# Decoder block: rotary causal self-attention, cross-attention, LoRA projection, layer norms

A Trainium2 kernel in raw Bass, and a series of changes to it. Each change is traced through the code, then its result is given.

The kernel runs four phases, `self_attention`, `between`, `cross_attention` and `finish`, each a block with one instruction stream per engine. Most matrix operands are split into a high and a low part, and the main products sum the three terms listed in `PARTS`. In the attention phases the tensor, scalar and vector engines walk the same schedule list in each loop trip: the tensor engine fills PSUM, the scalar engine takes the exp and most high parts, and the vector and GpSimd engines take maxima, masks, low parts and normalisation. Two-slot buffers such as `pf` and `pr` carry the steps. Inside a block, order between engines, and between most dependent instructions of one engine, comes from counted semaphores, with the helper `Sem.at` turning a loop trip and an index into a threshold.

## The inputs

The reference program's inputs, by name, type and shape:

~~~text
x: float32 [4, 256, 512]
ctx_4096: float32 [4, 1601, 512]
L0_attn_w_qkv: float32 [512, 6144]
L0_attn_w_o: float32 [4096, 512]
L0_xattn_Wq: float32 [1536, 512]
L0_xattn_Wk: float32 [384, 512]
L0_xattn_Wv: float32 [384, 512]
L0_xattn_Wo: float32 [512, 1536]
L0_ffn_lora_A: float32 [8, 16, 512]
L0_ffn_lora_B: float32 [8, 512, 16]
L0_ffn_W: float32 [512, 512]
L0_ffn_bias: float32 [512]
L0_ffn_lora_weights: float32 [8]
~~~

## The kernel

This version passes the check below. Parts that the changes do not touch are left out, as marked.

~~~python
from contextlib import ExitStack
import concourse.bass as bass
import numpy as np
from concourse import mybir
F32 = mybir.dt.float32
F32R = mybir.dt.float32r
ALU = mybir.AluOpType
ACT = mybir.ActivationFunctionType
X = mybir.AxisListType.X
P = 128
BANK = 512
HI, LO = 0, 1
PARTS = ((HI, HI), (HI, LO), (LO, HI))
NEG = -1e30
B, T, D = 4, 256, 512
TOK = B * T
C = D // P
TILES = TOK // P
EPS = 1e-5
KVH, GRP, HD = 8, 4, 128
NHALF, HALF = 2, 512
SCALE_A = HD ** -0.5
FEAT_A = (GRP + 2) * HD
CTX, KV2, G2, HD2 = 1601, 4, 4, 96
H2 = KV2 * G2
CTXP = CTX + 1
S2 = CTXP + T
SCALE_B = HD2 ** -0.5
# ... lines 29 to 31 left out
ROWB = HD2
def f(ap):
    return ap.bitcast(F32)
class Sem:
    def __init__(self, nc, stack, name, per=0, start=0):
        self.sem, self.per, self.start = stack.enter_context(nc.semaphore(name)), per, start
    def at(self, g, k):
        return g * self.per + (k + self.start)
TILE_V, TILE_K = GRP + 1, GRP
ROPED = (TILE_K, *range(GRP))
UNITS = 2 * B
# ... lines 43 to 63 left out
RINGED = ("proj", "vtr", "max", "row", "wo")
def self_attention(nc, x_t, x_rows, w_qkv, w_o, cos_t, sin_t, mask, eye, acc):
# ... lines 66 to 70 left out
    NR = len(ROPED)
    with ExitStack() as st:
        def sb(name, shape, dt=F32):
            return st.enter_context(nc.sbuf_tensor(name, shape, dt))
        def sem(name, per=0, start=0):
            return Sem(nc, st, name, per, start)
# ... lines 77 to 85 left out
        roped = sb("a_roped", [P, 2, HALF])
        qk = sb("a_qk", [P, 2, GRP + 1, HALF], F32R)
        vt = sb("a_vt", [P, HALF])
        v = sb("a_v", [P, 2, 4, HD], F32R)
        neg = sb("a_neg", [P, B, GRP, 2])
        negr = sb("a_negr", [P, B, GRP, 2], F32R)
        junk = sb("a_junk", [P, 2, T])
        row = sb("a_row", [1, 2, 2, HALF], F32R)
        pf = sb("a_pf", [P, 2, 3 * T])
        pr = sb("a_pr", [P, 2, 2, 3 * T], F32R)
        rsum = sb("a_rsum", [P, HALF])
        yf = sb("a_yf", [P, 2, HALF])
        y = sb("a_y", [P, 2, 2, GRP, T], F32R)
        ring = [st.enter_context(nc.psum_tensor(f"a_ring{i}", [P, BANK], F32)) for i in range(2)]
        ps_s = [st.enter_context(nc.psum_tensor(f"a_s{i}", [P, 2 * BANK], F32)) for i in range(2)]
        ps_o = st.enter_context(nc.psum_tensor("a_o", [P, BANK], F32))
        ps_l = st.enter_context(nc.psum_tensor("a_l", [P, BANK], F32))
# ... lines 103 to 115 left out
        row_made = sem("a_row_made", 2 * B)
        s_made, exp_done, masked = sem("a_s_made", UNITS), sem("a_exp_done", UNITS, 2), sem("a_masked", 2 * UNITS)
        p_hi, p_lo, pv_done = sem("a_p_hi", UNITS), sem("a_p_lo", UNITS, 2), sem("a_pv_done", UNITS)
        r_made, y_made = sem("a_r_made", UNITS), sem("a_y_made", UNITS, 1)
        y_hi, y_lo = sem("a_y_hi", UNITS), sem("a_y_lo", UNITS, 2)
        acc_done = sem("a_acc_done", 2 * B, 2)
        held = sem("a_held")
        blk = st.enter_context(nc.Block())
        def loop(e, body):
            with e.Fori(0, KVH - 1) as g:
                body(g, False)
            body(KVH - 1, True)
        def left(step, g):
# ... lines 129 to 145 left out
        def _(sp):
            for c in range(C):
                sp.dma_start(x_stage(c), x_t[:, c, :]).then_inc(x_in.sem, 16)
            sp.dma_start(raw[:], w_qkv[0]).then_inc(w_in.sem, 16)
            for dst, src in ((cos, cos_t), (sin, sin_t), (msk, mask), (idf, eye), (acc, x_rows)):
                sp.dma_start(dst[:], src).then_inc(consts_in.sem, 16)
            sp.wait_ge(w_hi.sem, w_hi.at(0, C))
            sp.wait_ge(w_lo.sem, w_lo.at(0, C))
            sp.dma_start(raw[:, :, 0:D], w_o[0]).then_inc(wo_in.sem, 16)
            for g in range(1, KVH):
                sp.wait_ge(wo_hi.sem, wo_hi.at(g, 0))
                sp.wait_ge(wo_lo.sem, wo_lo.at(g, 0))
                sp.dma_start(raw[:], w_qkv[g]).then_inc(w_in.sem, 16)
                sp.wait_ge(w_hi.sem, w_hi.at(g, C))
                sp.wait_ge(w_lo.sem, w_lo.at(g, C))
                sp.dma_start(raw[:, :, 0:D], w_o[g]).then_inc(wo_in.sem, 16)
# ... lines 162 to 321 left out
        def _(dve):
# ... lines 323 to 325 left out
            dve.sem_inc(rope_sum.sem, 2)
            dve.memset(f(ones[:]), 1.0).then_inc(const_made.sem, 1)
            dve.wait_ge(consts_in.sem, 80)
            dve.tensor_copy(idr[:], idf[:]).then_inc(const_made.sem, 1)
            def rope_end(g, r):
                n, j = divmod(r, NR)
# ... lines 332 to 337 left out
            def body(g, last):
                for step in sched:
# ... lines 340 to 343 left out
                    if kind == "proj" and arg[1] != TILE_V:
                        r = arg[0] * NR + ROPED.index(arg[1])
                        dve.wait_ge(was_swapped.sem, was_swapped.at(g, r + 1))
                        dve.wait_ge(rope_lo.sem, rope_lo.at(g, r - 1))
                        dve.tensor_tensor(roped[:, r % 2, :], bank[:], cos[:], ALU.mult).then_inc(was_cos.sem, 1)
                        if r % NR:
                            rope_end(g, r - 1)
# ... lines 351 to 353 left out
                        dve.wait_ge(v_hi.sem, v_hi.at(g, arg[0] + 1))
                        dve.tensor_tensor(v[:, LO].rearrange("p t d -> p (t d)"), bank[:],
                                          f(v[:, HI].rearrange("p t d -> p (t d)")), ALU.subtract)\
                           .then_inc(v_lo.sem, 1)
                    elif kind == "max":
                        b, h = arg
                        for qt in range(2):
                            if qt == 0:
                                dve.wait_ge(full.sem, full.at(g, k + 1))
                                dve.sem_inc(held.sem, 1)
                            dve.tensor_tensor_reduce(junk[:, qt, :], bank[:, qt * T:(qt + 1) * T], msk[:, qt, :], 1.0, NEG,
                                                     ALU.add, ALU.max, neg[:, b, h, qt:qt + 1]).then_inc(mx_made.sem, 1)
                        dve.wait_ge(mx_made.sem, mx_made.at(g, 2 * (b * GRP + h) + 2))
                        if h == GRP - 1:
                            dve.tensor_scalar(negr[:, b, :, :], neg[:, b, :, :], -1.0, None, ALU.mult)\
                               .then_inc(neg_made.sem, 1)
                    elif kind == "scores":
                        u = arg[0]
                        dve.wait_ge(p_hi.sem, p_hi.at(g, u + 1))
                        dve.tensor_tensor(pr[:, u % 2, LO, :], pf[:, u % 2, :], f(pr[:, u % 2, HI, :]), ALU.subtract)\
                           .then_inc(p_lo.sem, 1)
                    elif kind == "pv":
                        u = arg[0]
                        b, hp = u // 2, u % 2
                        dve.wait_ge(pv_done.sem, pv_done.at(g, u + 1))
                        dve.reciprocal(rsum[:], ps_l[:]).then_inc(r_made.sem, 1)
                        dve.wait_ge(r_made.sem, r_made.at(g, u + 1))
# ... lines 381 to 385 left out
                    elif kind == "wo":
                        b, tt = arg
                        dve.wait_ge(full.sem, full.at(g, k + 1))
                        dve.tensor_tensor(acc[:, 2 * b + tt, :], bank[:], acc[:, 2 * b + tt, :], ALU.add)\
                           .then_inc(acc_done.sem, 1)
# ... lines 391 to 393 left out
        def _(pool):
            pool.sem_inc(rope_lo.sem, 2)
            pool.sem_inc(y_lo.sem, 2)
            for c in range(C):
                pool.wait_ge(x_hi.sem, c + 1)
                pool.tensor_tensor(xt[:, LO, c, :], x_stage(c), f(xt[:, HI, c, :]), ALU.subtract).then_inc(x_lo.sem, 1)
            def split_w(g, c):
                pool.wait_ge(w_hi.sem, w_hi.at(g, c + 1))
                pool.tensor_tensor(w[:, LO, c, :], raw[:, c, :], f(w[:, HI, c, :]), ALU.subtract).then_inc(w_lo.sem, 1)
            for c in range(C):
                split_w(0, c)
# ... lines 405 to 408 left out
            def body(g, last):
                for step in sched:
# ... lines 411 to 422 left out
                            rope_low(g, r - 1)
                        if r % NR == NR - 1:
                            rope_low(g, r)
                    elif kind == "scores":
                        u = arg[0]
                        pool.wait_ge(exp_done.sem, exp_done.at(g, u + 1))
                        pool.sem_inc(held.sem, 1)
                        for i, blocks in enumerate((pf[:, u % 2, 0:2 * T].rearrange("p (h q) -> p h q", h=2)[:, :, 0:P],
                                                    pf[:, u % 2, 2 * T:3 * T].rearrange("p (h q) -> p h q", h=2))):
                            pool.affine_select(out=blocks, in_=blocks, pattern=[[0, 2], [1, P]], compare_op=ALU.is_ge,
                                               fill=0.0, base=0, channel_multiplier=-1).then_inc(masked.sem, 1)
                        if u >= 4 and not last:
                            split_w(g + 1, u - 4)
                    elif kind == "pv":
# ... lines 437 to 439 left out
                        pool.tensor_tensor(y[:, b % 2, LO, 2 * hp:2 * hp + 2, :].rearrange("p h q -> p (h q)"),
                                           yf[:, u % 2, :],
                                           f(y[:, b % 2, HI, 2 * hp:2 * hp + 2, :].rearrange("p h q -> p (h q)")),
                                           ALU.subtract).then_inc(y_lo.sem, 1)
            loop(pool, body)
def between(nc, eye, wq, acc, x1_dram, x1t_dram, q_dram):
    with ExitStack() as st:
        def sb(name, shape, dt=F32):
            return st.enter_context(nc.sbuf_tensor(name, shape, dt))
        def sem(name, start=0):
            return Sem(nc, st, name, 0, start).sem
# ... lines 451 to 458 left out
        ps_t = [st.enter_context(nc.psum_tensor(f"m_t{i}", [P, BANK], F32)) for i in range(2)]
        ps_q = [st.enter_context(nc.psum_tensor(f"m_q{i}", [P, BANK], F32)) for i in range(4)]
# ... lines 461 to 471 left out
        def _(sp):
            sp.dma_start(idf[:], eye).then_inc(eye_in, 16)
            for c in range(C):
                sp.dma_start(wraw[:, c, :], wq[:, c, :]).then_inc(w_in, 16)
            sp.wait_ge(x1_done, TILES)
            sp.dma_start(x1_dram, acc[:]).then_inc(out, 16)
            sp.wait_ge(xt_f, TILES)
            sp.dma_start(x1t_dram, x1t[:]).then_inc(out, 16)
            for k, (h, n) in enumerate(steps):
                sp.wait_ge(q_hi, k + 1)
                sp.wait_ge(q_lo, k + 1)
                for b in range(2):
                    sp.dma_start(q_dram[2 * n + b, h // G2, :, :, h % G2, :], f(q[:, k % 4, :, b * T:(b + 1) * T]))\
                      .then_inc(q_out[k % 4], 16)
            for i in range(4):
                sp.wait_ge(q_out[i], 32 * (len(steps) // 4))
            sp.wait_ge(out, 32)
        @blk.tensor
        def _(pe):
            pe.wait_ge(eye_in, 16)
            for t in range(TILES):
                pe.wait_ge(x1_done, t + 1)
                if t >= 2:
                    pe.wait_ge(xt_f, t - 1)
                for c in range(C):
                    mm = pe.transpose(ps_t[t % 2][:, c * P:(c + 1) * P], acc[:, t, c * P:(c + 1) * P], idf[:])
                mm.then_inc(turned, 1)
            pe.wait_ge(w_hi, C)
            pe.wait_ge(w_lo, C)
            pe.wait_ge(xt_hi, TILES)
            pe.wait_ge(xt_lo, TILES)
            for k, (h, n) in enumerate(steps):
                if k >= 4:
                    pe.wait_ge(q_lo, k - 3)
                i = 0
                for c in range(C):
                    for a, m in PARTS:
                        mm = pe.matmul(ps_q[k % 4][0:HD2, :], w[:, a, c, h * HD2:(h + 1) * HD2],
                                       xt[:, m, c, n * HALF:(n + 1) * HALF], start=i == 0, stop=i == 3 * C - 1)
                        i += 1
                mm.then_inc(q_full, 1)
        @blk.scalar
        def _(act):
            act.wait_ge(eps_done, 1)
            act.activation(std[:], mv[:, :, 1], ACT.Sqrt).then_inc(std_done, 1)
            for c in range(C):
                act.wait_ge(w_in, 16 * C)
                act.activation(w[:, HI, c, :], wraw[:, c, :], ACT.Copy).then_inc(w_hi, 1)
            for t in range(TILES):
                act.wait_ge(turned, t + 1)
                act.activation(x1t[:, :, t * P:(t + 1) * P], ps_t[t % 2][:].rearrange("p (c t) -> p c t", c=C), ACT.Copy)\
                   .then_inc(xt_f, 1)
            for k, (h, n) in enumerate(steps):
                act.wait_ge(q_full, k + 1)
                if k >= 4:
                    act.wait_ge(q_out[k % 4], 32 * (k // 4))
                act.activation(q[:, k % 4, HI, :], ps_q[k % 4][0:HD2, :], ACT.Copy).then_inc(q_hi, 1)
        @blk.vector
        def _(dve):
            for t in range(TILES):
                dve.bn_stats(stats[:, t, :], acc[:, t, :]).then_inc(stat_done, 1)
            for t in range(TILES):
                dve.wait_ge(stat_done, t + 1)
                dve.bn_aggr(mv[:, t, :], stats[:, t, :]).then_inc(mean_done, 1)
            dve.wait_ge(mean_done, TILES)
            dve.tensor_scalar(mv[:, :, 1], mv[:, :, 1], EPS, None, ALU.add).then_inc(eps_done, 1)
            dve.wait_ge(std_done, 1)
            dve.reciprocal(rstd[:], std[:]).then_inc(rstd_done, 1)
            dve.wait_ge(rstd_done, 1)
            for t in range(TILES):
                dve.tensor_scalar(acc[:, t, :], acc[:, t, :], mv[:, t, 0:1], rstd[:, t:t + 1], ALU.subtract, ALU.mult)\
                   .then_inc(x1_done, 1)
            for t in range(TILES):
                at = slice(t * P, (t + 1) * P)
                dve.wait_ge(xt_f, t + 1)
                dve.tensor_copy(xt[:, HI, :, at], x1t[:, :, at]).then_inc(xt_hi, 1)
                dve.wait_ge(xt_hi, t + 1)
                dve.tensor_tensor(xt[:, LO, :, at], x1t[:, :, at], f(xt[:, HI, :, at]), ALU.subtract).then_inc(xt_lo, 1)
            for k, (h, n) in enumerate(steps):
                dve.wait_ge(q_hi, k + 1)
                dve.tensor_tensor(q[:, k % 4, LO, :], ps_q[k % 4][0:HD2, :], f(q[:, k % 4, HI, :]), ALU.subtract)\
                   .then_inc(q_lo, 1)
        @blk.gpsimd
        def _(pool):
            for c in range(C):
                pool.wait_ge(w_hi, c + 1)
                pool.tensor_tensor(w[:, LO, c, :], wraw[:, c, :], f(w[:, HI, c, :]), ALU.subtract).then_inc(w_lo, 1)
CH = 256
CHUNKS = [(i * CH, CH) for i in range(6)] + [(6 * CH, S2 - 6 * CH)]
CHMAX = CHUNKS[-1][1]
TILES_OF_CHUNK = [[2 * i, 2 * i + 1] for i in range(6)] + [[14, 12, 13]]
GROUPS = 2 * KV2
PAIRS = (NT2 + 1) // 2
STEPS = GROUPS * PAIRS
MAXW = ((0, 2 * BANK), (2 * BANK, S2 - 2 * BANK))
# ... lines 567 to 571 left out
def schedule_b():
# ... lines 573 to 580 left out
    s += maxes + [("row", 0)]
    for k in range(STEPS):
        g, j = divmod(k, PAIRS)
        more = g + 1 < GROUPS
        if more and j == 0:
            s += [("max", g + 1, 0)]
        s += [("scores", k)]
        if more and j == PAIRS - 1:
            s += [("row", g + 1)]
        if k >= 2:
            s += [("pv", k - 2)]
        if more and j < PAIRS - 1:
            s += [("max", g + 1, j + 1)]
        if g and j == 3:
            s += [("sums", g - 1)]
        if g and j == 4:
            s += [("spread", g - 1)]
    return s + [("split", STEPS - 1), ("pv", STEPS - 2), ("pv", STEPS - 1), ("sums", GROUPS - 1), ("spread", GROUPS - 1)]
def cross_attention(nc, ctx_t, wk, wv, eye, x1t_dram, q_dram, y_dram):
    sched = schedule_b()
    proj = projections()
    NP = len(proj)
    NCH = len(CHUNKS)
    with ExitStack() as st:
        def sb(name, shape, dt=F32):
            return st.enter_context(nc.sbuf_tensor(name, shape, dt))
        def sem(name, per=0, start=0):
            return Sem(nc, st, name, per, start)
# ... lines 609 to 623 left out
        ps_s = [st.enter_context(nc.psum_tensor(f"b_s{i}", [P, 2 * BANK], F32)) for i in range(2)]
        ps_m = st.enter_context(nc.psum_tensor("b_m", [P, 2 * BANK], F32))
        ps_o = st.enter_context(nc.psum_tensor("b_o_ps", [P, BANK], F32))
        ps_x = st.enter_context(nc.psum_tensor("b_x", [P, BANK], F32))
# ... lines 628 to 634 left out
        neg_made, row_full, row_made = sem("b_neg_made", GROUPS), sem("b_row_full", GROUPS), sem("b_row_made", GROUPS)
        s_made, exp_done = sem("b_s_made", STEPS, 40), sem("b_exp_done", STEPS, 2)
        p_hi, p_lo, pv_done = sem("b_p_hi", STEPS), sem("b_p_lo", STEPS, 2), sem("b_pv_done", STEPS)
        o_out, sums, recips, spread = sem("b_o_out", GROUPS, 1), sem("b_sums", GROUPS), sem("b_recips", GROUPS), sem("b_spread", GROUPS)
        y_made, y_hi, y_lo = sem("b_y_made", GROUPS, 1), sem("b_y_hi", GROUPS), sem("b_y_lo", GROUPS, 1)
        y_out = sem("b_y_out", 16 * GROUPS, 16)
        held = sem("b_held")
        blk = st.enter_context(nc.Block())
        def bank_of(k):
            s = ps_s[(k % 4) // 2]
            return s[:, (k % 2) * BANK:(k % 2 + 1) * BANK]
        def keys_of(k):
            j = k % PAIRS
            return [(i, 2 * j + i) for i in range(2) if 2 * j + i < NT2]
        def shape_of(k):
            tiles = keys_of(k)
            return KT2[tiles[-1][1]][1], BANK * len(tiles)
        def w_stage(c):
            n = KV2 * HD2
            return pf[:].rearrange("p a b -> p (a b)")[:, c * n:(c + 1) * n]
        def high_part(act, b, k):
            rows, n = shape_of(k)
            act.wait_ge(exp_done.sem, exp_done.at(b, k + 1))
            if k >= 2:
                act.wait_ge(pv_done.sem, pv_done.at(b, k - 1))
            act.activation(pr[0:rows, k % 2, HI, 0:n], pf[0:rows, k % 2, 0:n], ACT.Copy).then_inc(p_hi.sem, 1)
        def low_part(dve, b, k):
            rows, n = shape_of(k)
            dve.wait_ge(p_hi.sem, p_hi.at(b, k + 1))
            dve.tensor_tensor(pr[0:rows, k % 2, LO, 0:n], pf[0:rows, k % 2, 0:n], f(pr[0:rows, k % 2, HI, 0:n]),
                              ALU.subtract).then_inc(p_lo.sem, 1)
        def split_hidden(act, b, j):
            n = CHUNKS[j][1]
            act.wait_ge(h_in.sem, h_in.at(b, 16 * (j + 1) + (16 if j == NCH - 1 else 0)))
            if j >= 2:
                act.wait_ge(full.sem, full.at(b, max(k for k, p in enumerate(proj) if p[1] == j - 2) + 1))
            act.activation(hid[:, j % 2, HI, :, 0:n], hraw[:, :, 0:n], ACT.Copy).then_inc(h_hi.sem, 1)
        @blk.sync
        def _(sp):
            sp.dma_start(idf[:], eye).then_inc(eye_in.sem, 16)
            for i, src in enumerate((wk, wv)):
                if i:
                    sp.wait_ge(w_lo.sem, C)
                sp.dma_start(pf[:].rearrange("p a b -> p (a b)")[:, 0:C * KV2 * HD2], src).then_inc(w_in.sem, 16)
            for b in range(B):
                for j, (c0, n) in enumerate(CHUNKS):
                    sp.wait_ge(h_lo.sem, h_lo.at(b, j * C))
                    own = min(n, CTXP - c0)
                    sp.dma_start(hraw[:, :, 0:own],
                                 ctx_t[b, :, :, c0:c0 + own]).then_inc(h_in.sem, 16)
                    if own < n:
                        sp.dma_start(hraw[:, :, own:n], x1t_dram[:, :, b * T:(b + 1) * T]).then_inc(h_in.sem, 16)
                for kv in range(2):
                    sp.wait_ge(s_made.sem, s_made.at(b, (kv - 1) * 2 * PAIRS))
                    sp.dma_start(f(q[0:HD2, kv]), q_dram[b, kv].rearrange("d r h t -> d r (h t)"))\
                      .then_inc(q_in[kv].sem, 16)
                for g in range(GROUPS):
                    sp.wait_ge(y_lo.sem, y_lo.at(b, g + 1))
                    sp.wait_ge(y_hi.sem, y_hi.at(b, g + 1))
                    sp.dma_start(y_dram[:, :, 2 * g:2 * g + 2, b * T:(b + 1) * T],
                                 f(y[:]).rearrange("d r (h t) -> d r h t", h=2)).then_inc(y_out.sem, 16)
                    if g in (1, 3):
                        kv = (g - 1) // 2 + 2
                        sp.wait_ge(s_made.sem, s_made.at(b, (g + 1) * PAIRS))
                        sp.dma_start(f(q[0:HD2, kv % 2]),
                                     q_dram[b, kv].rearrange("d r h t -> d r (h t)"))\
                          .then_inc(q_in[kv % 2].sem, 16)
            sp.wait_ge(y_out.sem, y_out.at(B - 1, 16 * GROUPS))
        @blk.tensor
        def _(pe):
# ... lines 705 to 742 left out
            def shift_row(g, b):
# ... lines 744 to 749 left out
                mm.then_inc(row_full.sem, 1)
            def scores(k, b):
                g = k // PAIRS
                kv, hp = divmod(g, 2)
                if k == 0:
                    pe.wait_ge(kv_lo.sem, kv_lo.at(b, NP))
                if k % PAIRS == 0:
                    pe.wait_ge(row_made.sem, row_made.at(b, g + 1))
                pe.wait_ge(exp_done.sem, exp_done.at(b, k - 1))
                for i, t in keys_of(k):
                    t0, rows = KT2[t]
# ... lines 761 to 764 left out
            def values(k, b):
                g, j = divmod(k, PAIRS)
                pe.wait_ge(p_hi.sem, p_hi.at(b, k + 1))
                pe.wait_ge(p_lo.sem, p_lo.at(b, k + 1))
                if j == 0:
                    pe.wait_ge(o_out.sem, o_out.at(b, g))
                for i, t in keys_of(k):
                    rows = KT2[t][1]
                    for s, (a, m) in enumerate(PARTS):
                        mm = pe.matmul(ps_o[0:HD2 + 1, :], v[0:rows, a, t, g // 2, :],
                                       pr[0:rows, k % 2, m, i * BANK:(i + 1) * BANK],
                                       start=t == 0 and s == 0, stop=t == NT2 - 1 and s == 2)
                mm.then_inc(pv_done.sem, 1)
            def sum_columns(g, b):
                pe.wait_ge(o_out.sem, o_out.at(b, g + 1))
                pe.wait_ge(row_made.sem, row_made.at(b, min(g + 2, GROUPS)))
                pe.sem_inc(held.sem, 1)
                for t in range(4):
                    mm = pe.transpose(ps_x[:, t:t + 1], o[HD2:HD2 + 1, t * P:(t + 1) * P], idf[HD2:HD2 + 1, HD2:HD2 + 1])
                mm.then_inc(sums.sem, 1)
            def spread_recips(g, b):
                pe.wait_ge(recips.sem, recips.at(b, g + 1))
                for t in range(4):
                    mm = pe.matmul(ps_x[0:HD2, t * P:(t + 1) * P], rec[:, t:t + 1].to_broadcast([P, HD2]), idf[:],
                                   start=True, stop=True)
                mm.then_inc(spread.sem, 1)
            with pe.Fori(0, B) as b:
                for kind, *arg in sched:
                    if kind == "split":
                        continue
                    {"proj": project, "max": coarse, "row": shift_row, "scores": scores, "pv": values,
                     "sums": sum_columns, "spread": spread_recips}[kind](*arg, b)
        @blk.scalar
        def _(act):
            act.sem_inc(exp_done.sem, 2)
            act.sem_inc(o_out.sem, 1)
            for i, wt in enumerate((w_k, w_v)):
                act.wait_ge(w_in.sem, 16 * (i + 1))
                for c in range(C):
                    act.activation(wt[:, HI, c, :], w_stage(c), ACT.Copy).then_inc(w_hi.sem, 1)
            with act.Fori(0, B) as b:
                for kind, *arg in sched:
                    if kind == "proj":
                        k = arg[0]
                        what, j, i = proj[k]
                        c0, n = CHUNKS[j]
                        if (what, i) == ("k", 0):
                            if j == 0:
                                split_hidden(act, b, 0)
                            if j + 1 < NCH:
                                split_hidden(act, b, j + 1)
                        act.wait_ge(full.sem, full.at(b, k + 1))
                        if what == "k":
                            act.activation(kt[0:HD2, HI, i, c0:c0 + n], bank_of(k)[0:HD2, 0:n], ACT.Copy).then_inc(kv_hi.sem, 1)
                        else:
                            rows = KT2[i][1]
                            act.activation(v[0:rows, HI, i, :, 0:HD2],
                                           bank_of(k)[0:rows, 0:KV2 * HD2].rearrange("p (h d) -> p h d", h=KV2), ACT.Copy)\
                               .then_inc(kv_hi.sem, 1)
                    elif kind == "row":
                        g = arg[0]
                        kv, hp = divmod(g, 2)
                        act.wait_ge(row_full.sem, row_full.at(b, g + 1))
                        act.activation(q[ROWB:ROWB + 1, kv % 2, HI, hp * BANK:(hp + 1) * BANK], ps_x[0:1, :], ACT.Copy)\
                           .then_inc(row_made.sem, 1)
                    elif kind == "scores":
                        k = arg[0]
                        if k:
                            high_part(act, b, k - 1)
                        rows, n = shape_of(k)
                        act.wait_ge(s_made.sem, s_made.at(b, k + 1))
                        act.wait_ge(p_lo.sem, p_lo.at(b, k - 1))
                        act.activation(pf[0:rows, k % 2, 0:n], ps_s[k % 2][0:rows, 0:n], ACT.Exp, scale=SCALE_B)\
                           .then_inc(exp_done.sem, 1)
                    elif kind == "split":
                        high_part(act, b, arg[0])
                    elif kind == "pv" and arg[0] % PAIRS == PAIRS - 1:
                        k = arg[0]
                        g = k // PAIRS
                        act.wait_ge(pv_done.sem, pv_done.at(b, k + 1))
                        act.wait_ge(y_made.sem, y_made.at(b, g))
                        act.activation(o[:], ps_o[0:HD2 + 1, :], ACT.Copy).then_inc(o_out.sem, 1)
        @blk.vector
        def _(dve):
            dve.sem_inc(mx_made.sem, 1)
            dve.sem_inc(p_lo.sem, 2)
            dve.sem_inc(y_made.sem, 1)
            for ap, value in ((v[:, HI, :, :, HD2], 1.0), (v[:, LO, :, :, HD2], 0.0), (kt[ROWB:ROWB + 1, HI], 1.0),
                              (kt[ROWB:ROWB + 1, LO], 0.0), (q[ROWB:ROWB + 1, 0, LO], 0.0), (q[ROWB:ROWB + 1, 1, LO], 0.0)):
                dve.memset(f(ap), value).then_inc(const_made.sem, 1)
            dve.wait_ge(eye_in.sem, 16)
            dve.tensor_copy(idr[:], idf[:]).then_inc(const_made.sem, 2)
            with dve.Fori(0, B) as b:
                for kind, *arg in sched:
                    if kind == "proj":
                        k = arg[0]
                        what, j, i = proj[k]
                        c0, n = CHUNKS[j]
                        dve.wait_ge(kv_hi.sem, kv_hi.at(b, k + 1))
                        if what == "k":
                            dve.tensor_tensor(kt[0:HD2, LO, i, c0:c0 + n], bank_of(k)[0:HD2, 0:n],
                                              f(kt[0:HD2, HI, i, c0:c0 + n]), ALU.subtract).then_inc(kv_lo.sem, 1)
                        else:
                            rows = KT2[i][1]
                            dve.tensor_tensor(v[0:rows, LO, i, :, 0:HD2],
                                              bank_of(k)[0:rows, 0:KV2 * HD2].rearrange("p (h d) -> p h d", h=KV2),
                                              f(v[0:rows, HI, i, :, 0:HD2]), ALU.subtract).then_inc(kv_lo.sem, 1)
                    elif kind == "max":
                        g, i = arg
                        t, half = divmod(i, 2)
                        dve.wait_ge(m_full.sem, m_full.at(b, 8 * g + i + 1))
                        dve.reduce_max(mx[:, g % 2, t, half:half + 1], ps_m[:, 0:MAXW[half][1]], X).then_inc(mx_made.sem, 1)
                        if i == 7:
                            dve.wait_ge(mx_made.sem, mx_made.at(b, 8 * g + 8))
                            dve.reduce_max(neg[:, g % 2, :], mx[:, g % 2], X, negate=True).then_inc(neg_made.sem, 1)
                    elif kind == "scores" and arg[0] or kind == "split":
                        low_part(dve, b, arg[0] - (kind == "scores"))
                    elif kind == "sums":
                        g = arg[0]
                        dve.wait_ge(sums.sem, sums.at(b, g + 1))
                        dve.reciprocal(rec[:], ps_x[:, 0:4]).then_inc(recips.sem, 1)
                    elif kind == "spread":
                        g = arg[0]
                        dve.wait_ge(spread.sem, spread.at(b, g + 1))
                        dve.wait_ge(y_lo.sem, y_lo.at(b, g))
                        dve.tensor_tensor(yf[:], ps_x[0:HD2, :], o[0:HD2, :], ALU.mult).then_inc(y_made.sem, 1)
                        dve.wait_ge(y_made.sem, y_made.at(b, g + 1))
                        dve.wait_ge(y_out.sem, y_out.at(b, 16 * g))
                        dve.tensor_copy(y[:, HI, :], yf[:]).then_inc(y_hi.sem, 1)
        @blk.gpsimd
        def _(pool):
            pool.sem_inc(h_lo.sem, 1)
            pool.sem_inc(y_lo.sem, 1)
            pool.sem_inc(s_made.sem, 40)
            pool.sem_inc(y_out.sem, 16)
            for i, wt in enumerate((w_k, w_v)):
                for c in range(C):
                    pool.wait_ge(w_hi.sem, i * C + c + 1)
                    pool.tensor_tensor(wt[:, LO, c, :], w_stage(c), f(wt[:, HI, c, :]), ALU.subtract).then_inc(w_lo.sem, 1)
            with pool.Fori(0, B) as b:
                for j, (c0, n) in enumerate(CHUNKS):
                    pool.wait_ge(h_hi.sem, h_hi.at(b, j + 1))
                    for c in range(C):
                        pool.tensor_tensor(hid[:, j % 2, LO, c, 0:n], hraw[:, c, 0:n], f(hid[:, j % 2, HI, c, 0:n]),
                                           ALU.subtract).then_inc(h_lo.sem, 1)
                for g in range(GROUPS):
                    pool.wait_ge(y_hi.sem, y_hi.at(b, g + 1))
                    pool.tensor_tensor(y[:, LO, :], yf[:], f(y[:, HI, :]), ALU.subtract).then_inc(y_lo.sem, 1)
def finish(nc, wo, w_t, lora_a, lora_bt, lora_w, bias, eye, x1_dram, y_dram, out_dram):
    NRK = 128
    ALPHA_OVER_RANK = 2.0
    with ExitStack() as st:
        def sb(name, shape, dt=F32):
            return st.enter_context(nc.sbuf_tensor(name, shape, dt))
        def sem(name):
            return st.enter_context(nc.semaphore(name))
# ... lines 921 to 930 left out
        stats, mv = sb("c_stats", [P, 2, 6]), sb("c_mv", [P, 2, 2])
        std, rstd = sb("c_std", [P, 2]), sb("c_rstd", [P, 2])
        ps_w = [st.enter_context(nc.psum_tensor(f"c_w{i}", [P, BANK], F32)) for i in range(2)]
        ps_y = [st.enter_context(nc.psum_tensor(f"c_y{i}", [P, BANK], F32)) for i in range(2)]
        ps_t, ps_f = (st.enter_context(nc.psum_tensor(f"c_{k}_ps", [P, BANK], F32)) for k in "tf")
        names = ("small_in wt_in wo_in lb_done w_full w_sum w_hi w_lo wo_hi wo_lo x1_in y_full turned t_hi t_lo "
                 "f_full z_done stat_done mean_done eps_done std_done rstd_done normed biased").split()
        (small_in, wt_in, wo_in, lb_done, w_full, w_sum, w_hi, w_lo, wo_hi, wo_lo, x1_in, y_full, turned, t_hi, t_lo,
         f_full, z_done, stat_done, mean_done, eps_done, std_done, rstd_done, normed, biased) = (
            sem(f"c_{n}") for n in names)
        out_done = [sem(f"c_out_done{i}") for i in range(2)]
        y_in = [sem(f"c_y_in{i}") for i in range(2)]
        norms = []
        for t in range(TILES + 1):
            norms += [(t, 0)] * (t < TILES) + [(t - 1, 1)] * (t >= 1)
        nth = {x: i for i, x in enumerate(norms)}
        blk = st.enter_context(nc.Block())
        @blk.sync
        def _(sp):
            for h in range(4):
                if h:
                    sp.wait_ge(wo_lo, 4 * h)
                sp.dma_start(woraw[:], wo[:, 4 * h:4 * h + 4, :]).then_inc(wo_in, 16)
                if h == 0:
                    for dst, src in ((la, lora_a), (lb, lora_bt), (lw, lora_w), (idf, eye)):
                        sp.dma_start(dst[:], src).then_inc(small_in, 16)
                    sp.dma_start(wt[:], w_t).then_inc(wt_in, 16)
                    sp.dma_start(bias_s[:], bias.to_broadcast([P, D])).then_inc(small_in, 16)
                    sp.dma_start(x1[:], x1_dram).then_inc(x1_in, 16)
                if h < 2:
                    sp.dma_start(f(y[:, h]), y_dram[:, :, :, h * T:(h + 1) * T]).then_inc(y_in[h], 16)
            for b in range(2, B):
                sp.wait_ge(y_full, 2 * (b - 1))
                sp.dma_start(f(y[:, b % 2]), y_dram[:, :, :, b * T:(b + 1) * T]).then_inc(y_in[b % 2], 16)
            for t in range(TILES):
                sp.wait_ge(normed, nth[(t, 1)] + 1)
                sp.dma_start(out_dram[t * P:(t + 1) * P, :], z[:, t % 2, :]).then_inc(out_done[t % 2], 16)
            for i in range(2):
                sp.wait_ge(out_done[i], 16 * (TILES // 2))
        @blk.tensor
        def _(pe):
            pe.wait_ge(small_in, 80)
            pe.wait_ge(lb_done, 1)
            for c in range(C):
                if c >= 2:
# ... lines 976 to 979 left out
            def project(t):
                b = t // 2
                pe.wait_ge(y_in[b % 2], 16 * (b // 2 + 1))
                if t >= 2:
                    pe.wait_ge(z_done, nth[(t - 2, 0)] + 1)
                i = 0
                for h in range(H2):
# ... lines 987 to 991 left out
            def turn(t):
                pe.wait_ge(normed, nth[(t, 0)] + 1)
                if t:
                    pe.wait_ge(t_lo, t)
# ... lines 996 to 1018 left out
        def _(act):
            for h in range(H2):
                act.wait_ge(wo_in, 16 * (h // 4 + 1))
                act.activation(wo_s[:, HI, h, :], woraw[:, h % 4, :], ACT.Copy).then_inc(wo_hi, 1)
            for c in range(C):
                act.wait_ge(w_sum, c + 1)
                act.activation(ws[:, HI, c, :], wt[:, c, :], ACT.Copy).then_inc(w_hi, 1)
            for i, (t, which) in enumerate(norms):
                act.wait_ge(eps_done, i + 1)
                act.activation(std[:, i % 2:i % 2 + 1], mv[:, i % 2, 1:2], ACT.Sqrt).then_inc(std_done, 1)
                if which == 0:
                    act.wait_ge(turned, t + 1)
                    if t:
                        act.wait_ge(f_full, t)
                    act.activation(x2t[:, HI, :], ps_t[:], ACT.Copy).then_inc(t_hi, 1)
        @blk.vector
        def _(dve):
            dve.wait_ge(small_in, 80)
            dve.tensor_scalar(lb[:], lb[:], lw[:, 0:1], ALPHA_OVER_RANK, ALU.mult, ALU.mult).then_inc(lb_done, 1)
            dve.wait_ge(wt_in, 16)
            for c in range(C):
                dve.wait_ge(w_full, c + 1)
                dve.tensor_tensor(wt[:, c, :], ps_w[c % 2][:], wt[:, c, :], ALU.add).then_inc(w_sum, 1)
            dve.wait_ge(x1_in, 16)
            for i, (t, which) in enumerate(norms):
                s = i % 2
                if which == 0:
                    dve.wait_ge(y_full, t + 1)
                    dve.tensor_tensor(x2[:, t % 2, :], ps_y[t % 2][:], x1[:, t, :], ALU.add).then_inc(z_done, 1)
                    row = x2[:, t % 2, :]
                else:
                    dve.wait_ge(turned, t + 1)
                    dve.tensor_tensor(x2[:, t % 2, :], x2[:, t % 2, :], bias_s[:], ALU.add).then_inc(biased, 1)
                    dve.wait_ge(t_hi, t + 1)
                    dve.tensor_tensor(x2t[:, LO, :], ps_t[:], f(x2t[:, HI, :]), ALU.subtract).then_inc(t_lo, 1)
                    dve.wait_ge(f_full, t + 1)
                    dve.wait_ge(biased, t + 1)
                    if t >= 2:
                        dve.wait_ge(out_done[t % 2], 16 * (t // 2))
                    dve.tensor_tensor(z[:, t % 2, :], ps_f[:], x2[:, t % 2, :], ALU.add).then_inc(z_done, 1)
                    row = z[:, t % 2, :]
                dve.wait_ge(z_done, i + 1)
                dve.bn_stats(stats[:, s, :], row).then_inc(stat_done, 1)
                dve.wait_ge(stat_done, i + 1)
                dve.bn_aggr(mv[:, s, :], stats[:, s, :]).then_inc(mean_done, 1)
                dve.wait_ge(mean_done, i + 1)
                dve.tensor_scalar(mv[:, s, 1:2], mv[:, s, 1:2], EPS, None, ALU.add).then_inc(eps_done, 1)
                dve.wait_ge(std_done, i + 1)
                dve.reciprocal(rstd[:, s:s + 1], std[:, s:s + 1]).then_inc(rstd_done, 1)
                dve.wait_ge(rstd_done, i + 1)
                dve.tensor_scalar(row, row, mv[:, s, 0:1], rstd[:, s:s + 1], ALU.subtract, ALU.mult).then_inc(normed, 1)
        @blk.gpsimd
        def _(pool):
            for h in range(H2):
                pool.wait_ge(wo_hi, h + 1)
                pool.tensor_tensor(wo_s[:, LO, h, :], woraw[:, h % 4, :], f(wo_s[:, HI, h, :]), ALU.subtract).then_inc(wo_lo, 1)
            for c in range(C):
                pool.wait_ge(w_hi, c + 1)
                pool.tensor_tensor(ws[:, LO, c, :], wt[:, c, :], f(ws[:, HI, c, :]), ALU.subtract).then_inc(w_lo, 1)
def program(nc, x_t, x_rows, w_qkv, w_o, cos_t, sin_t, mask, eye, ctx_t, wq, wk, wv, wo2, w_t, lora_a, lora_bt,
            lora_w, bias, out):
    x1_dram = nc.dram_tensor("x1_rows", [P, TILES, D], F32).ap()
    x1t_dram = nc.dram_tensor("x1_t", [P, C, TOK], F32).ap()
    q_dram = nc.dram_tensor("queries", [B, KV2, HD2, 2, G2, T], F32).ap()
    y_dram = nc.dram_tensor("attended", [HD2, 2, H2, TOK], F32).ap()
    with ExitStack() as st:
        acc = st.enter_context(nc.sbuf_tensor("acc", [P, TILES, D], F32))
# ... lines 1086 to 1089 left out
def kernel(x, ctx_4096, L0_attn_w_qkv, L0_attn_w_o, L0_xattn_Wq, L0_xattn_Wk, L0_xattn_Wv, L0_xattn_Wo,
# ... lines 1091 to 1093 left out
    def chunked(w):
        return w.reshape(C, P, -1).transpose(1, 0, 2)
# ... lines 1096 to 1106 left out
    arrays = {
# ... lines 1108 to 1111 left out
        "cos_t": np.tile(np.concatenate([cos, cos]), (1, HALF // T)),
        "sin_t": np.tile(np.concatenate([-sin, sin]), (1, HALF // T)),
# ... lines 1114 to 1128 left out
    aps = {k: nc.dram_tensor(f"in_{k}", a.shape, mybir.dt.from_np(a.dtype), kind="ExternalInput").ap()
           for k, a in arrays.items()}
    out = nc.dram_tensor("out_0", (TOK, D), F32, kind="ExternalOutput").ap()
# ... lines 1132 to 1135 left out
~~~

## The check

Each version is built for the chip and then run in the instruction-level simulator with its race detector on. The run must end, and the outputs must be finite and agree with the reference within bounds. A version can fail by a data race (a PSUM bank conflict among them), a semaphore race, a deadlock, NaN or inf, wrong values, a read of memory that it has not written, or a refusal by the build. The simulator fills memory that was never written with NaN and refuses most reads of bytes that still belong to an earlier tile.

## Change 1, to the kernel above

~~~diff
--- before.py
+++ after.py
@@ -584,18 +584,18 @@
         more = g + 1 < GROUPS
         if more and j == 0:
             s += [("max", g + 1, 0)]
-        s += [("scores", k)]
         if more and j == PAIRS - 1:
             s += [("row", g + 1)]
+        s += [("scores", k)]
+        if more and j < PAIRS - 1:
+            s += [("max", g + 1, j + 1)]
         if k >= 2:
             s += [("pv", k - 2)]
-        if more and j < PAIRS - 1:
-            s += [("max", g + 1, j + 1)]
         if g and j == 3:
             s += [("sums", g - 1)]
         if g and j == 4:
             s += [("spread", g - 1)]
-    return s + [("split", STEPS - 1), ("pv", STEPS - 2), ("pv", STEPS - 1), ("sums", GROUPS - 1), ("spread", GROUPS - 1)]
+    return s + [("pv", STEPS - 2), ("pv", STEPS - 1), ("sums", GROUPS - 1), ("spread", GROUPS - 1)]
 def cross_attention(nc, ctx_t, wk, wv, eye, x1t_dram, q_dram, y_dram):
     sched = schedule_b()
     proj = projections()
@@ -638,7 +638,6 @@
         o_out, sums, recips, spread = sem("b_o_out", GROUPS, 1), sem("b_sums", GROUPS), sem("b_recips", GROUPS), sem("b_spread", GROUPS)
         y_made, y_hi, y_lo = sem("b_y_made", GROUPS, 1), sem("b_y_hi", GROUPS), sem("b_y_lo", GROUPS, 1)
         y_out = sem("b_y_out", 16 * GROUPS, 16)
-        held = sem("b_held")
         blk = st.enter_context(nc.Block())
         def bank_of(k):
             s = ps_s[(k % 4) // 2]
@@ -652,17 +651,6 @@
         def w_stage(c):
             n = KV2 * HD2
             return pf[:].rearrange("p a b -> p (a b)")[:, c * n:(c + 1) * n]
-        def high_part(act, b, k):
-            rows, n = shape_of(k)
-            act.wait_ge(exp_done.sem, exp_done.at(b, k + 1))
-            if k >= 2:
-                act.wait_ge(pv_done.sem, pv_done.at(b, k - 1))
-            act.activation(pr[0:rows, k % 2, HI, 0:n], pf[0:rows, k % 2, 0:n], ACT.Copy).then_inc(p_hi.sem, 1)
-        def low_part(dve, b, k):
-            rows, n = shape_of(k)
-            dve.wait_ge(p_hi.sem, p_hi.at(b, k + 1))
-            dve.tensor_tensor(pr[0:rows, k % 2, LO, 0:n], pf[0:rows, k % 2, 0:n], f(pr[0:rows, k % 2, HI, 0:n]),
-                              ALU.subtract).then_inc(p_lo.sem, 1)
         def split_hidden(act, b, j):
             n = CHUNKS[j][1]
             act.wait_ge(h_in.sem, h_in.at(b, 16 * (j + 1) + (16 if j == NCH - 1 else 0)))
@@ -778,7 +766,7 @@
             def sum_columns(g, b):
                 pe.wait_ge(o_out.sem, o_out.at(b, g + 1))
                 pe.wait_ge(row_made.sem, row_made.at(b, min(g + 2, GROUPS)))
-                pe.sem_inc(held.sem, 1)
+                pe.wait_ge(const_made.sem, 8)
                 for t in range(4):
                     mm = pe.transpose(ps_x[:, t:t + 1], o[HD2:HD2 + 1, t * P:(t + 1) * P], idf[HD2:HD2 + 1, HD2:HD2 + 1])
                 mm.then_inc(sums.sem, 1)
@@ -790,8 +778,6 @@
                 mm.then_inc(spread.sem, 1)
             with pe.Fori(0, B) as b:
                 for kind, *arg in sched:
-                    if kind == "split":
-                        continue
                     {"proj": project, "max": coarse, "row": shift_row, "scores": scores, "pv": values,
                      "sums": sum_columns, "spread": spread_recips}[kind](*arg, b)
         @blk.scalar
@@ -829,15 +815,15 @@
                            .then_inc(row_made.sem, 1)
                     elif kind == "scores":
                         k = arg[0]
-                        if k:
-                            high_part(act, b, k - 1)
                         rows, n = shape_of(k)
                         act.wait_ge(s_made.sem, s_made.at(b, k + 1))
                         act.wait_ge(p_lo.sem, p_lo.at(b, k - 1))
                         act.activation(pf[0:rows, k % 2, 0:n], ps_s[k % 2][0:rows, 0:n], ACT.Exp, scale=SCALE_B)\
                            .then_inc(exp_done.sem, 1)
-                    elif kind == "split":
-                        high_part(act, b, arg[0])
+                        act.wait_ge(exp_done.sem, exp_done.at(b, k + 1))
+                        if k >= 2:
+                            act.wait_ge(pv_done.sem, pv_done.at(b, k - 1))
+                        act.activation(pr[0:rows, k % 2, HI, 0:n], pf[0:rows, k % 2, 0:n], ACT.Copy).then_inc(p_hi.sem, 1)
                     elif kind == "pv" and arg[0] % PAIRS == PAIRS - 1:
                         k = arg[0]
                         g = k // PAIRS
@@ -877,8 +863,12 @@
                         if i == 7:
                             dve.wait_ge(mx_made.sem, mx_made.at(b, 8 * g + 8))
                             dve.reduce_max(neg[:, g % 2, :], mx[:, g % 2], X, negate=True).then_inc(neg_made.sem, 1)
-                    elif kind == "scores" and arg[0] or kind == "split":
-                        low_part(dve, b, arg[0] - (kind == "scores"))
+                    elif kind == "scores":
+                        k = arg[0]
+                        rows, n = shape_of(k)
+                        dve.wait_ge(p_hi.sem, p_hi.at(b, k + 1))
+                        dve.tensor_tensor(pr[0:rows, k % 2, LO, 0:n], pf[0:rows, k % 2, 0:n], f(pr[0:rows, k % 2, HI, 0:n]),
+                                          ALU.subtract).then_inc(p_lo.sem, 1)
                     elif kind == "sums":
                         g = arg[0]
                         dve.wait_ge(sums.sem, sums.at(b, g + 1))
~~~

The change computes the high and low parts of `pr` for step k within that step's `scores` entry, drops `split`, reorders `row`, `max` and `pv` in `schedule_b`, and replaces the `held` increment with a `const_made` wait. Two things are to be checked: whether no cycle of waits forms among the engines in the new order, and whether `const_made` reaches 8 without depending on `sum_columns`.

In step k the scalar engine waits for `scores` k, for the low part of step k - 2, for its own exp and, from k = 2, for `pv_done.at(b, k - 1)`, the product of step k - 2. The tensor engine issues that product after `scores` k and `max`. `values(k - 2, b)` needs the parts of step k - 2, and `scores(k, b)` needs the exp of step k - 2, both two entries back. The vector engine's earlier reduction out of `ps_m` lies in step k - 1, or ahead of `scores` k when j is 0. `row` g + 1 now precedes `scores`, yet `("max", g + 1, 7)`, which raises `neg_made`, stands one step earlier. The low part of step k waits only for that step's copy. No circle closes.

The vector engine raises `const_made` by 1 in six memsets and by 2 in `dve.tensor_copy(idr[:], idf[:])`, 8 in all, ahead of `dve.Fori(0, B)`. The one wait among these is for `eye_in`, raised by the first DMA of the sync block, which stands behind no wait there. So 8 arrives independently of `sum_columns`, and the threshold holds on all four trips.

Verdict: it passes the check.

Result: the version passed the check.

## Change 2, on top of change 1

~~~diff
--- before.py
+++ after.py
@@ -638,6 +638,7 @@
         o_out, sums, recips, spread = sem("b_o_out", GROUPS, 1), sem("b_sums", GROUPS), sem("b_recips", GROUPS), sem("b_spread", GROUPS)
         y_made, y_hi, y_lo = sem("b_y_made", GROUPS, 1), sem("b_y_hi", GROUPS), sem("b_y_lo", GROUPS, 1)
         y_out = sem("b_y_out", 16 * GROUPS, 16)
+        held = sem("b_held")
         blk = st.enter_context(nc.Block())
         def bank_of(k):
             s = ps_s[(k % 4) // 2]
@@ -766,7 +767,7 @@
             def sum_columns(g, b):
                 pe.wait_ge(o_out.sem, o_out.at(b, g + 1))
                 pe.wait_ge(row_made.sem, row_made.at(b, min(g + 2, GROUPS)))
-                pe.wait_ge(const_made.sem, 8)
+                pe.sem_inc(held.sem, 1)
                 for t in range(4):
                     mm = pe.transpose(ps_x[:, t:t + 1], o[HD2:HD2 + 1, t * P:(t + 1) * P], idf[HD2:HD2 + 1, HD2:HD2 + 1])
                 mm.then_inc(sums.sem, 1)
@@ -924,11 +925,10 @@
         ps_y = [st.enter_context(nc.psum_tensor(f"c_y{i}", [P, BANK], F32)) for i in range(2)]
         ps_t, ps_f = (st.enter_context(nc.psum_tensor(f"c_{k}_ps", [P, BANK], F32)) for k in "tf")
         names = ("small_in wt_in wo_in lb_done w_full w_sum w_hi w_lo wo_hi wo_lo x1_in y_full turned t_hi t_lo "
-                 "f_full z_done stat_done mean_done eps_done std_done rstd_done normed biased").split()
+                 "f_full z_done stat_done mean_done eps_done std_done rstd_done normed biased out_done").split()
         (small_in, wt_in, wo_in, lb_done, w_full, w_sum, w_hi, w_lo, wo_hi, wo_lo, x1_in, y_full, turned, t_hi, t_lo,
-         f_full, z_done, stat_done, mean_done, eps_done, std_done, rstd_done, normed, biased) = (
+         f_full, z_done, stat_done, mean_done, eps_done, std_done, rstd_done, normed, biased, out_done) = (
             sem(f"c_{n}") for n in names)
-        out_done = [sem(f"c_out_done{i}") for i in range(2)]
         y_in = [sem(f"c_y_in{i}") for i in range(2)]
         norms = []
         for t in range(TILES + 1):
@@ -954,9 +954,8 @@
                 sp.dma_start(f(y[:, b % 2]), y_dram[:, :, :, b * T:(b + 1) * T]).then_inc(y_in[b % 2], 16)
             for t in range(TILES):
                 sp.wait_ge(normed, nth[(t, 1)] + 1)
-                sp.dma_start(out_dram[t * P:(t + 1) * P, :], z[:, t % 2, :]).then_inc(out_done[t % 2], 16)
-            for i in range(2):
-                sp.wait_ge(out_done[i], 16 * (TILES // 2))
+                sp.dma_start(out_dram[t * P:(t + 1) * P, :], z[:, t % 2, :]).then_inc(out_done, 16)
+            sp.wait_ge(out_done, 16 * TILES)
         @blk.tensor
         def _(pe):
             pe.wait_ge(small_in, 80)
@@ -1044,7 +1043,7 @@
                     dve.wait_ge(f_full, t + 1)
                     dve.wait_ge(biased, t + 1)
                     if t >= 2:
-                        dve.wait_ge(out_done[t % 2], 16 * (t // 2))
+                        dve.wait_ge(out_done, 16 * (t - 1))
                     dve.tensor_tensor(z[:, t % 2, :], ps_f[:], x2[:, t % 2, :], ALU.add).then_inc(z_done, 1)
                     row = z[:, t % 2, :]
                 dve.wait_ge(z_done, i + 1)
~~~

The change restores the `held` increment in place of the `const_made` wait in `sum_columns`, and merges the two `out_done` semaphores of `finish` into one counted over all tiles. Two things are to be checked: whether the constants read by `sum_columns` are ordered before it by other waits, and whether `out_done` at `16 * (t - 1)` proves that the store from `z[:, t % 2, :]` has ended.

`sum_columns` reads `o`, covered by `o_out.at(b, g + 1)`, and the constant `idf`. The vector block waits for `eye_in` at 16 before its loop, and its queue is strict FIFO, so each `kv_lo` increment inside the loop comes after that DMA has landed. `scores(0, b)` waits for `kv_lo.at(b, NP)` and precedes every `sum_columns` on the tensor queue. `idf` is thus ordered without `const_made`, and the `held` increment is harmless.

In `finish`, `norms` puts (0, 1) at index 2, (1, 1) at 4 and (2, 1) at 6. The sync engine issues the store of tile 0 at `normed` 3 and that of tile 1 at `normed` 5, with no wait for the first store in between. Both add 16 to the one `out_done`. For t = 2 the vector engine waits for `16 * (t - 1)`, which is 16, before rewriting `z[:, 0, :]`.

By then both stores can be in flight. The Trainium skill's page "DMA: Bandwidth & Descriptors" warns that early completions of a second DMA fill the count of the first when they share a semaphore. Reaching 16 does not prove that tile 0 has left `z`: a semaphore race.

Verdict: it fails with a semaphore race.

Result: the version failed with a semaphore race.

~~~text
SemaphoreRace: DVE (I-8584) waits for semaphore $214 c_out_done >= 16, which can be met by SP (I-7776) (incremented it to 16) and also by SP (I-7778) (incremented it to 32): on hardware the wait may pass after either.
~~~

## Change 3, to the kernel above

~~~diff
--- before.py
+++ after.py
@@ -877,8 +877,12 @@
                         if i == 7:
                             dve.wait_ge(mx_made.sem, mx_made.at(b, 8 * g + 8))
                             dve.reduce_max(neg[:, g % 2, :], mx[:, g % 2], X, negate=True).then_inc(neg_made.sem, 1)
-                    elif kind == "scores" and arg[0] or kind == "split":
-                        low_part(dve, b, arg[0] - (kind == "scores"))
+                    elif kind == "scores":
+                        k = arg[0]
+                        rows, n = shape_of(k)
+                        dve.wait_ge(p_hi.sem, p_hi.at(b, k + 1))
+                        dve.tensor_tensor(pr[0:rows, k % 2, LO, 0:n], pf[0:rows, k % 2, 0:n], f(pr[0:rows, k % 2, HI, 0:n]),
+                                          ALU.subtract).then_inc(p_lo.sem, 1)
                     elif kind == "sums":
                         g = arg[0]
                         dve.wait_ge(sums.sem, sums.at(b, g + 1))
~~~

The change makes the vector engine compute the low part of step k in the `scores` entry for k, without using `split`, while the scalar engine's order is unchanged. Two things are to be checked: whether `p_hi.at(b, k + 1)` can be reached without the scalar engine waiting on later vector work, and whether every step's low part is written once before `values` reads it.

`high_part` makes the copy of step k first in the scalar entry for step k + 1, or in `split` for step 63. It waits for the exp of step k and for the product of step k - 2. That exp needs `scores` k and the low part of step k - 2. The tensor engine issues the product in step k, and it needs the parts of step k - 2. Ahead of it, at j = 7, stands `row` g + 1, whose `neg_made` comes from `("max", g + 1, 7)`, in step k - 1 of the vector queue. Reductions needed before that product also precede `scores` k on the vector queue. While the vector engine blocks in entry k, nothing behind that entry is needed, so `p_hi.at(b, k + 1)` is reached.

Each trip has 64 `scores` entries, so `p_lo` rises once per step. `values` waits for `p_lo.at(b, k + 1)`, which is 64b + k + 3: the starting 2 and every low part through step k. The low write follows the copy, which awaited the product two steps back. For steps 0 and 1 of a later trip, the copy into `o` had already awaited `pv_done.at(b, 64)` of the preceding trip.

Verdict: it passes the check.

Result: the version passed the check.

## Change 4, on top of change 1

~~~diff
--- before.py
+++ after.py
@@ -89,7 +89,7 @@
         v = sb("a_v", [P, 2, 4, HD], F32R)
         neg = sb("a_neg", [P, B, GRP, 2])
         negr = sb("a_negr", [P, B, GRP, 2], F32R)
-        junk = sb("a_junk", [P, 2, T])
+        junk = sb("a_junk", [P, T])
         row = sb("a_row", [1, 2, 2, HALF], F32R)
         pf = sb("a_pf", [P, 2, 3 * T])
         pr = sb("a_pr", [P, 2, 2, 3 * T], F32R)
@@ -361,10 +361,10 @@
                             if qt == 0:
                                 dve.wait_ge(full.sem, full.at(g, k + 1))
                                 dve.sem_inc(held.sem, 1)
-                            dve.tensor_tensor_reduce(junk[:, qt, :], bank[:, qt * T:(qt + 1) * T], msk[:, qt, :], 1.0, NEG,
+                            dve.tensor_tensor_reduce(junk[:], bank[:, qt * T:(qt + 1) * T], msk[:, qt, :], 1.0, NEG,
                                                      ALU.add, ALU.max, neg[:, b, h, qt:qt + 1]).then_inc(mx_made.sem, 1)
-                        dve.wait_ge(mx_made.sem, mx_made.at(g, 2 * (b * GRP + h) + 2))
                         if h == GRP - 1:
+                            dve.wait_ge(mx_made.sem, mx_made.at(g, 2 * (b * GRP + h) + 2))
                             dve.tensor_scalar(negr[:, b, :, :], neg[:, b, :, :], -1.0, None, ALU.mult)\
                                .then_inc(neg_made.sem, 1)
                     elif kind == "scores":
@@ -638,6 +638,7 @@
         o_out, sums, recips, spread = sem("b_o_out", GROUPS, 1), sem("b_sums", GROUPS), sem("b_recips", GROUPS), sem("b_spread", GROUPS)
         y_made, y_hi, y_lo = sem("b_y_made", GROUPS, 1), sem("b_y_hi", GROUPS), sem("b_y_lo", GROUPS, 1)
         y_out = sem("b_y_out", 16 * GROUPS, 16)
+        held = sem("b_held")
         blk = st.enter_context(nc.Block())
         def bank_of(k):
             s = ps_s[(k % 4) // 2]
@@ -766,7 +767,7 @@
             def sum_columns(g, b):
                 pe.wait_ge(o_out.sem, o_out.at(b, g + 1))
                 pe.wait_ge(row_made.sem, row_made.at(b, min(g + 2, GROUPS)))
-                pe.wait_ge(const_made.sem, 8)
+                pe.sem_inc(held.sem, 1)
                 for t in range(4):
                     mm = pe.transpose(ps_x[:, t:t + 1], o[HD2:HD2 + 1, t * P:(t + 1) * P], idf[HD2:HD2 + 1, HD2:HD2 + 1])
                 mm.then_inc(sums.sem, 1)
@@ -924,11 +925,10 @@
         ps_y = [st.enter_context(nc.psum_tensor(f"c_y{i}", [P, BANK], F32)) for i in range(2)]
         ps_t, ps_f = (st.enter_context(nc.psum_tensor(f"c_{k}_ps", [P, BANK], F32)) for k in "tf")
         names = ("small_in wt_in wo_in lb_done w_full w_sum w_hi w_lo wo_hi wo_lo x1_in y_full turned t_hi t_lo "
-                 "f_full z_done stat_done mean_done eps_done std_done rstd_done normed biased").split()
+                 "f_full z_done stat_done mean_done eps_done std_done rstd_done normed biased out_done").split()
         (small_in, wt_in, wo_in, lb_done, w_full, w_sum, w_hi, w_lo, wo_hi, wo_lo, x1_in, y_full, turned, t_hi, t_lo,
-         f_full, z_done, stat_done, mean_done, eps_done, std_done, rstd_done, normed, biased) = (
+         f_full, z_done, stat_done, mean_done, eps_done, std_done, rstd_done, normed, biased, out_done) = (
             sem(f"c_{n}") for n in names)
-        out_done = [sem(f"c_out_done{i}") for i in range(2)]
         y_in = [sem(f"c_y_in{i}") for i in range(2)]
         norms = []
         for t in range(TILES + 1):
@@ -954,9 +954,8 @@
                 sp.dma_start(f(y[:, b % 2]), y_dram[:, :, :, b * T:(b + 1) * T]).then_inc(y_in[b % 2], 16)
             for t in range(TILES):
                 sp.wait_ge(normed, nth[(t, 1)] + 1)
-                sp.dma_start(out_dram[t * P:(t + 1) * P, :], z[:, t % 2, :]).then_inc(out_done[t % 2], 16)
-            for i in range(2):
-                sp.wait_ge(out_done[i], 16 * (TILES // 2))
+                sp.dma_start(out_dram[t * P:(t + 1) * P, :], z[:, t % 2, :]).then_inc(out_done, 16)
+            sp.wait_ge(out_done, 16 * TILES)
         @blk.tensor
         def _(pe):
             pe.wait_ge(small_in, 80)
@@ -1044,7 +1043,7 @@
                     dve.wait_ge(f_full, t + 1)
                     dve.wait_ge(biased, t + 1)
                     if t >= 2:
-                        dve.wait_ge(out_done[t % 2], 16 * (t // 2))
+                        dve.wait_ge(out_done, 16 * (t - 1))
                     dve.tensor_tensor(z[:, t % 2, :], ps_f[:], x2[:, t % 2, :], ALU.add).then_inc(z_done, 1)
                     row = z[:, t % 2, :]
                 dve.wait_ge(z_done, i + 1)
~~~

The change gives `junk` one slot, moves the `mx_made` wait under `h == GRP - 1`, restores the `held` increment in `sum_columns`, and merges the two `out_done` semaphores. Two things are to be checked: whether successive writes of `junk` are ordered as the check requires, and whether `out_done` at `16 * (t - 1)` proves that the store from `z[:, t % 2, :]` has ended.

Each `max` entry issues two `tensor_tensor_reduce` instructions. The one with `qt` 0 waits for `full`; the one with `qt` 1 has no wait in front of it. Both now write the whole of `junk[:]`. Each raises `mx_made`, but the wait on that count stands under `h == GRP - 1`, after the second reduction of h = 3. In the first entry the second write of `junk` is thus not ordered behind completion of the first.

The Trainium skill's page "VectorE: DVE Perf Modes" calls the drain between two such instructions a start-to-start gap, not a data-visibility fence, so queue order does not replace the wait. The check meets a data race on `junk`. The two maxima go to separate columns of `neg`, so on a chip this clash would touch scratch only.

`out_done` carries a second fault. The stores of tiles 0 and 1 can both be in flight when t = 2 waits for 16, and either can supply it, so it does not prove that `z[:, 0, :]` has been stored. It is met later: `finish` reads `x1_dram`, which `between` stores from the `acc` that `self_attention` fills.

Verdict: it fails with a data race.

Result: the version failed with a data race.

~~~text
RaceCondition: Single-core race (core 0)
WRITE(a_junk) without proper synchronization with prior op WRITE(a_junk) which is DVE instruction #19, but this WRITE is only synchronized with DVE instructions through #17.
Prior Instruction I-1925 : DVE TENSOR_TENSOR_REDUCE_ADD_MAX out=[dt.float32@a_junk_set:[[256, 128], [1, 256]], dt.float32@a_neg_set:[[32, 128], [1, 1]]] in=[dt.float32@a_ring1_set:[[512, 128], [1, 256]], dt.float32@a_mask_set:[[512, 128], [1, 256]], -1000000000000000000000000000000, 1] isa_opcode=174 verify=True op_name=TENSOR_TENSOR_REDUCE_ADD_MAX rd1_en=True subdim=0 shape=CustomDveShape.TTSS imm2=0.0 row=1 perf_max=0 stateful=False 
[cut]
~~~
